# A change to a kernel

A Trainium2 kernel in Tile for eight cores. Each change is traced through the code before it is run; then its result is given, and at the end why.

## The inputs

From the reference program:

~~~python
kernel_name = 'mk_macaron_d1_jaxref_r4_72aa84'
~~~

The reference program's inputs, by name, type and shape, before any split over the cores:

~~~text
L0_attn_x: bfloat16 [8, 512, 512]
L0_attn_W_q: bfloat16 [512, 512]
L0_attn_W_k: bfloat16 [512, 128]
L0_attn_W_v: bfloat16 [512, 128]
L0_attn_W_o: bfloat16 [512, 512]
L0_ffn_w_gate: bfloat16 [512, 2048]
L0_ffn_w_up: bfloat16 [512, 2048]
L0_ffn_w_down: bfloat16 [2048, 512]
~~~

## The kernel

This version passes the check below.

~~~python
import numpy as np
import concourse.bass as bass
from concourse import mybir
BF = mybir.dt.bfloat16
F16 = mybir.dt.float16
F32 = mybir.dt.float32
I16 = mybir.dt.int16
U16 = mybir.dt.uint16
Alu = mybir.AluOpType
Act = mybir.ActivationFunctionType
AX = mybir.AxisListType.X
D, S, I = 512, 512, 2048
EPS = 1e-5
def input_shard_spec():
    return {"L0_attn_x": (("core_a", "core_b", "hbm"), None, None)}
def _tables():
    half = 16
    freqs = 1.0 / 10000.0 ** (np.arange(half, dtype=np.float32) / half)
    ang = np.arange(S, dtype=np.float32)[:, None] * freqs[None, :]
    cos, sin = np.cos(ang).astype(np.float32), np.sin(ang).astype(np.float32)
    c = np.zeros((32, S), np.float32)
    s = np.zeros((32, S), np.float32)
    c[0::2], c[1::2] = cos.T, cos.T
    s[0::2], s[1::2] = -sin.T, sin.T
    swap = np.zeros((128, 128), np.float32)
    for i in range(128):
        swap[i, i ^ 1] = 1.0
    r = np.float32(32.0 ** -0.25)
    return np.tile(c, (4, 1)) * r, np.tile(s, (4, 1)) * r, swap, np.eye(128, dtype=np.float32)
def kernel(tc, ins, outs):
    nc = tc.nc
    x_in = ins["L0_attn_x"]
    out = outs[0]
    V, A, G, PE = nc.vector, nc.scalar, nc.gpsimd, nc.tensor
    const = tc.sbuf_pool(name="const", bufs=1)
    work = tc.sbuf_pool(name="work", bufs=2)
    psum = tc.psum_pool(name="psum", bufs=1)
    with const as cp, work as wp, psum as pp, tc.manual_schedule():
        xb = [cp.tile([128, D], BF, name=f"xb{t}") for t in range(4)]
        xr = x_in[0].rearrange("(t p) d -> t p d", p=128)
        ctab, stab, swapm, eye = _tables()
        ident = cp.tile([128, 128], F16, name="ident")
        swp = cp.tile([128, 128], F16, name="swp")
        cos_t = cp.tile([128, S], F16, name="cos_t")
        sin_t = cp.tile([128, S], F16, name="sin_t")
        wg = [cp.tile([128, 4, 512], BF, name=f"wg{b}") for b in range(4)]
        wu = [cp.tile([128, 4, 512], BF, name=f"wu{b}") for b in range(4)]
        wd = [cp.tile([128, 4, 512], BF, name=f"wd{b}") for b in range(4)]
        wq = cp.tile([128, 4, 512], BF, name="wq")
        wk = cp.tile([128, 4, 128], BF, name="wk")
        wv = cp.tile([128, 4, 128], BF, name="wv")
        wo = cp.tile([128, 4, 512], BF, name="wo")
        gr = ins["L0_ffn_w_gate"].rearrange("(k p) i -> p k i", p=128)
        ur = ins["L0_ffn_w_up"].rearrange("(k p) i -> p k i", p=128)
        dr = ins["L0_ffn_w_down"].rearrange("(b p j) h -> b p j h", p=128, j=4)
        def ld_g(e, b):
            e.dma_start(out=wg[b][:], in_=gr[:, :, b * 512:(b + 1) * 512])
        def ld_u(e, b):
            e.dma_start(out=wu[b][:], in_=ur[:, :, b * 512:(b + 1) * 512])
        def ld_d(e, b):
            e.dma_start(out=wd[b][:], in_=dr[b])
        def ld_w(e, dst, name):
            e.dma_start(out=dst[:], in_=ins[name].rearrange("(k p) i -> p k i", p=128))
        sy, sc = nc.sync, nc.scalar
        sy.dma_start(out=xb[0][:], in_=xr[0])
        sc.dma_start(out=xb[1][:], in_=xr[1])
        G.dma_start(out=ident[:], in_=nc.inline_tensor(eye, name="eye_c")[:, :])
        ld_g(sy, 0)
        ld_u(sc, 0)
        sy.dma_start(out=xb[2][:], in_=xr[2])
        sy.dma_start(out=xb[3][:], in_=xr[3])
        ld_g(sy, 1)
        ld_u(sy, 1)
        ld_d(sy, 0)
        ld_g(sy, 2)
        ld_u(sy, 2)
        ld_d(sy, 1)
        ld_g(sy, 3)
        ld_u(sy, 3)
        ld_d(sy, 2)
        ld_d(sy, 3)
        ld_w(sy, wk, "L0_attn_W_k")
        ld_w(sy, wq, "L0_attn_W_q")
        ld_w(sy, wv, "L0_attn_W_v")
        ld_w(sy, wo, "L0_attn_W_o")
        G.dma_start(out=swp[:], in_=nc.inline_tensor(swapm, name="swap_c")[:, :])
        G.dma_start(out=cos_t[:], in_=nc.inline_tensor(ctab, name="cos_c")[:, :])
        G.dma_start(out=sin_t[:], in_=nc.inline_tensor(stab, name="sin_c")[:, :])
        nhalf = cp.tile([128, 1], F32, name="nhalf")
        G.memset(nhalf[:], -0.5)
        warm = cp.tile([128, 1], F32, name="warm")
        A.activation(warm[:], nhalf[:], Act.Silu)
        vv = cp.tile([128, 4, 4, 33], F16, name="vv")
        turn = [0]
        def bank(tag="sa"):
            return pp.tile([128, 512], F32, name=tag, tag=tag, bufs=4 if tag == "sa" else 2)
        def bank2():
            turn[0] = (turn[0] + 1) % 3
            tag = "sb" if turn[0] == 0 else "sa"
            return [bank(tag), bank(tag)]
        def acc_tile(i, shape):
            return pp.tile(shape, F32, name=f"acc{i}", tag=f"acc{i}", bufs=1)
        def ln_stats(src):
            st = wp.tile([128, 6], F32, name="bnst", tag="bnst", bufs=3)
            V.bn_stats(st[:], src)
            return src, st
        def ln_rstd(sv):
            src, st = sv
            mv = wp.tile([128, 2], F32, name="bnmv", tag="bnmv", bufs=3)
            rs = wp.tile([128, 2], F32, name="bnrs", tag="bnrs", bufs=3)
            V.bn_aggr(mv[:], st[:])
            V.tensor_scalar(rs[:, 0:1], mv[:, 1:2], EPS, None, Alu.add)
            G.tensor_tensor(rs[:, 1:2], rs[:, 0:1], nhalf[:], Alu.pow)
            return src, mv, rs
        def ln_norm(sv):
            src, mv, rs = sv
            xn = wp.tile([128, D], F16, name="xn", tag="xn", bufs=3)
            V.tensor_scalar(xn[:], src, mv[:, 0:1], rs[:, 1:2], Alu.subtract, Alu.mult)
            return xn
        def ln_a(*srcs):
            sv = [ln_stats(x) for x in srcs]
            sv = [ln_rstd(x) for x in sv]
            return [ln_norm(x) for x in sv]
        def t_tile(tag="sa"):
            return pp.tile([128, 4, 128], F16, name="tp", tag=tag, bufs={"sa": 4, "sb": 2}.get(tag, 1))
        def ln_b(xn, dstT, t, tag="sa"):
            tp = t_tile(tag)
            for k in range(4):
                PE.transpose(tp[:, k, :], xn[:, k * 128:(k + 1) * 128], ident[:])
            A.copy(dstT[:, :, t * 128:(t + 1) * 128], tp[:])
        class Ffn:
            def __init__(self, xT, c0, n, tanh=False):
                self.xT, self.c0, self.n, self.tanh = xT, c0, n, tanh
                self.s, self.hs = {}, {}
            def mm(self, ps, w, b, j0, js):
                n = self.n
                lw = w[b][:].rearrange("p k (c j) -> p k j c", j=4)
                for j in js:
                    for k in range(4):
                        PE.matmul(ps[:, j * n:(j + 1) * n], lhsT=lw[:, k, j0 + j, :],
                                  rhs=self.xT[:, k, self.c0:self.c0 + n], start=(k == 0), stop=(k == 3))
            def gu(self, b):
                n, J = self.n, 512 // self.n
                s16 = wp.tile([128, 4, n], F16, name="s16", tag="s16", bufs=3)
                u16 = wp.tile([128, 4, n], F16, name="u16", tag="u16", bufs=2)
                for j0 in range(0, 4, J):
                    gp, up = bank2()
                    self.mm(gp, wg, b, j0, range(J))
                    A.activation(s16[:, j0:j0 + J, :], gp[:].rearrange("p (j n) -> p j n", j=J), Act.Silu)
                    self.mm(up, wu, b, j0, range(J))
                    A.copy(u16[:, j0:j0 + J, :], up[:].rearrange("p (j n) -> p j n", j=J))
                self.s[b] = s16, u16
            def gu_steps(self, b):
                n = self.n
                s16 = wp.tile([128, 4, n], F16, name="s16", tag="s16", bufs=3)
                u16 = wp.tile([128, 4, n], F16, name="u16", tag="u16", bufs=2)
                self.s[b] = s16, u16
                gp = bank("sb")
                gv = gp[:].rearrange("p (j n) -> p j n", j=4)
                self.mm(gp, wg, b, 0, (0, 1))
                yield 1
                self.mm(gp, wg, b, 0, (2, 3))
                if self.tanh:
                    t16 = wp.tile([128, 4, n], F16, name="t16", tag="t16", bufs=1)
                    g16 = wp.tile([128, 4, n], F16, name="g16", tag="g16", bufs=1)
                    A.activation(t16[:], gv, Act.Tanh, scale=0.5)
                    A.copy(g16[:], gv)
                    G.tensor_tensor(t16[:], t16[:], g16[:], Alu.mult)
                    G.tensor_tensor(t16[:], t16[:], g16[:], Alu.add)
                else:
                    A.activation(s16[:], gv, Act.Silu)
                yield 1
                up = bank("sb")
                self.mm(up, wu, b, 0, (0, 1))
                yield 1
                self.mm(up, wu, b, 0, (2, 3))
                A.copy(u16[:], up[:].rearrange("p (j n) -> p j n", j=4))
                if self.tanh:
                    G.tensor_tensor(s16[:], t16[:], u16[:], Alu.mult)
                yield 1
            def sp(self, b, hmul=None):
                for _ in self.sp_steps(b, hmul):
                    pass
            def sp_steps(self, b, hmul=None):
                n = self.n
                s16, u16 = self.s.pop(b)
                if self.tanh:
                    h = s16
                else:
                    h = wp.tile([128, 4, n], F16, name="h", tag="h", bufs=2)
                    V.tensor_tensor(h[:], s16[:], u16[:], Alu.mult)
                ab = wp.tile([128, 7, n], F16, name="ab", tag="ab", bufs=2)
                V.tensor_single_scalar(ab[:, 0:4, :].bitcast(U16), h[:].bitcast(U16), 0x7FFF, Alu.bitwise_and)
                V.tensor_scalar(ab[:, 4:7, :].bitcast(I16), ab[:, 0:3, :].bitcast(I16), 1, None, Alu.add)
                yield 1
                mx = wp.tile([128, 2, 2, n], F16, name="mx", tag="mx", bufs=1)
                V.tensor_tensor(mx[:, 0], ab[:, 2:5:2, :], ab[:, 3:6:2, :], Alu.max)
                V.tensor_tensor(mx[:, 1], ab[:, 2:5:2, :], ab[:, 3:6:2, :], Alu.min)
                yield 1
                th = wp.tile([128, 2, 2, n], F16, name="th", tag="th", bufs=1)
                a0 = ab[:, 1:5, :]
                pr = bass.AP(a0.tensor, a0.offset, [list(a0.ap[0]), [2 * n, 2], [3 * n, 2], [1, n]])
                def bc(i):
                    return mx[:, i].unsqueeze(2).to_broadcast([128, 2, 2, n])
                V.tensor_tensor(th[:], pr, bc(0), Alu.min)
                yield 1
                V.tensor_tensor(th[:], th[:], bc(1), Alu.max)
                mk = wp.tile([128, 4, n], F16, name="mk", tag="mk", bufs=2)
                V.tensor_tensor(mk[:], ab[:, 0:4, :], th[:].rearrange("p a b n -> p (a b) n"), Alu.is_ge)
                hs = wp.tile([128, 4, n], F16, name="hs", tag="hs", bufs=4)
                (hmul or G).tensor_tensor(hs[:], mk[:], h[:], Alu.mult)
                self.hs[b] = hs
                yield 1
            def dn(self, b, accs):
                hs = self.hs.pop(b)
                for tt, acc in enumerate(accs):
                    for j in range(4):
                        PE.matmul(acc[:], lhsT=hs[:, j, tt * 128:(tt + 1) * 128], rhs=wd[b][:, j, :],
                                  start=(b == 0 and j == 0), stop=(b == 3 and j == 3))
        x1 = [cp.tile([128, D], F32, name=f"x1_{t}") for t in range(4)]
        x2 = [cp.tile([128, D], F32, name=f"x2_{t}") for t in range(4)]
        xT1 = cp.tile([128, 4, S], F16, name="xT1")
        xT2 = cp.tile([128, 4, S], F16, name="xT2")
        xT3 = xT1
        qT = [cp.tile([128, S], F16, name=f"qT{m}") for m in range(4)]
        kz = [cp.tile([128, S], F16, name=f"kz{g}") for g in range(4)]
        def rope_proj(dst, lw, c0):
            n = 256
            ps = bank()
            for k in range(4):
                PE.matmul(ps[:, 0:n], lhsT=lw(k), rhs=xT2[:, k, c0:c0 + n], start=(k == 0), stop=(k == 3))
            q16 = wp.tile([128, n], F16, name="q16", tag="q16", bufs=4)
            A.copy(q16[:], ps[:, 0:n])
            return q16, dst, c0
        def rope_fin(st):
            q16, dst, c0 = st
            n = 256
            ps = bank("sb")
            PE.matmul(ps[:, 0:n], lhsT=swp[:], rhs=q16[:], start=True, stop=True)
            t1 = wp.tile([128, n], F16, name="t1", tag="t1", bufs=2)
            t2 = wp.tile([128, n], F16, name="t2", tag="t2", bufs=2)
            G.tensor_tensor(t1[:], q16[:], cos_t[:, c0:c0 + n], Alu.mult)
            V.tensor_tensor(t2[:], ps[:, 0:n], sin_t[:, c0:c0 + n], Alu.mult)
            if dst is None:
                for g in range(4):
                    r = slice(32 * g, 32 * g + 32)
                    V.tensor_tensor(kz[g][r, c0:c0 + n], t1[r, :], t2[r, :], Alu.add)
            else:
                V.tensor_tensor(dst[:, c0:c0 + n], t1[:], t2[:], Alu.add)
        def k_proj(half):
            return rope_proj(None, lambda k: wk[:, k, :], half * 256)
        def q_proj(half, m):
            return rope_proj(qT[m], lambda k: wq[:, k, m * 128:(m + 1) * 128], half * 256)
        def v_proj(t):
            ps = bank()
            for k in range(4):
                PE.matmul(ps[:, 0:128], lhsT=xT2[:, k, t * 128:(t + 1) * 128], rhs=wv[:, k, :], start=(k == 0), stop=(k == 3))
            A.copy(vv[:, t, :, 0:32], ps[:, 0:128].rearrange("p (g d) -> p g d", g=4))
        def two():
            return [acc_tile(i, [128, 512]) for i in range(2)]
        def emit1(t0, acc):
            for i in range(2):
                V.scalar_tensor_tensor(x1[t0 + i][:], acc[i][:], 0.5, xb[t0 + i][:], Alu.mult, Alu.add)
            return ln_a(x1[t0][:], x1[t0 + 1][:])
        fa, fb = Ffn(xT1, 0, 256), Ffn(xT1, 256, 256)
        xn = ln_a(xb[0][:], xb[1][:])
        for t in range(2):
            ln_b(xn[t], xT1, t)
        fa.gu(0)
        xn = ln_a(xb[2][:], xb[3][:])
        for g in range(4):
            G.memset(kz[g][:], 0.0)
        G.memset(vv[:], 1.0)
        fa.sp(0)
        for t in range(2):
            ln_b(xn[t], xT1, 2 + t)
        fa.gu(1)
        fa.sp(1)
        fa.gu(2)
        acc = two()
        fa.dn(0, acc)
        fa.sp(2)
        fa.gu(3)
        fa.dn(1, acc)
        fa.sp(3)
        fb.gu(0)
        fa.dn(2, acc)
        fb.sp(0)
        fb.gu(1)
        fa.dn(3, acc)
        xn = emit1(0, acc)
        fb.sp(1)
        fb.gu(2)
        acc = two()
        fb.dn(0, acc)
        fb.sp(2)
        fb.gu(3)
        A.activation(warm[:], nhalf[:], Act.Exp)
        fb.dn(1, acc)
        for t in range(2):
            ln_b(xn[t], xT2, t)
        fb.sp(3, V)
        kp = k_proj(0)
        qp = [q_proj(0, m) for m in range(2)]
        fb.dn(2, acc)
        rope_fin(kp)
        v_proj(0)
        v_proj(1)
        fb.dn(3, acc)
        xn = emit1(2, acc)
        rope_fin(qp[0])
        qp += [q_proj(0, m) for m in range(2, 4)]
        for i in range(1, 4):
            rope_fin(qp[i])
        for t in range(2):
            ln_b(xn[t], xT2, 2 + t)
        kp = k_proj(1)
        v_proj(2)
        rope_fin(kp)
        v_proj(3)
        pend, av, o16 = {}, {}, {}
        cur = {}
        def score(t, m, g):
            if g == 0:
                cur["p"] = wp.tile([128, 4, 512], F16, name="p16", tag="p16", bufs=3)
                cur["n"] = wp.tile([128, 4], F32, name="nm", tag="nm", bufs=4)
            p16, nm = cur["p"], cur["n"]
            ps = bank()
            PE.matmul(ps[:], lhsT=qT[m][:, t * 128:(t + 1) * 128], rhs=kz[g][:], start=True, stop=True)
            V.tensor_reduce(nm[:, g:g + 1], ps[:], AX, Alu.max, negate=True)
            A.activation(p16[:, g, :], ps[:], Act.Exp, bias=nm[:, g:g + 1])
            if g == 3:
                pT = wp.tile([128, 16, 128], F16, name="pT", tag="pT", bufs=3)
                nc.sync.dma_start_transpose(pT[:], p16[:].rearrange("p g k -> p (g k)"))
                pend[t, m] = pT
        def av_steps(t, m):
            if m == 0:
                o16[t] = wp.tile([128, 16, 32], F16, name="o16", tag="o16", bufs=2)
            if m % 2 == 0:
                av[0] = acc_tile(1, [128, 8, 33])
            a = av[0]
            pT = pend.pop((t, m))
            for g in range(4):
                for kt in range(4):
                    PE.matmul(a[:, 4 * (m % 2) + g, :], lhsT=pT[:, 4 * g + kt, :], rhs=vv[:, kt, g, :],
                              start=(kt == 0), stop=(kt == 3))
                if g < 3:
                    yield 1
            if m % 2 == 1:
                rc = wp.tile([128, 8], F32, name="rc", tag="rc", bufs=2)
                V.reciprocal(rc[:], a[:, :, 32])
                V.tensor_tensor(o16[t][:, 4 * m - 4:4 * m + 4, :], a[:, :, 0:32],
                                rc[:].unsqueeze(2).to_broadcast([128, 8, 32]), Alu.mult)
            yield 1
        def fin_steps(t):
            tag = ("sb", "acc0", "sa", "sa")[t]
            tp = t_tile(tag)
            of = o16.pop(t)[:].rearrange("p h d -> p (h d)")
            for k in range(4):
                PE.transpose(tp[:, k, :], of[:, k * 128:(k + 1) * 128], ident[:])
            oT = wp.tile([128, 4, 128], F16, name="oT", tag="oT", bufs=2)
            A.copy(oT[:], tp[:])
            yield 1
            ps = acc_tile(0, [128, 512]) if tag == "acc0" else bank(tag)
            for k in range(4):
                PE.matmul(ps[:], lhsT=oT[:, k, :], rhs=wo[:, k, :], start=(k == 0), stop=(k == 3))
            yield 1
            V.tensor_tensor(x2[t][:], ps[:], x1[t][:], Alu.add)
            sv = ln_stats(x2[t][:])
            yield 1
            sv = ln_rstd(sv)
            yield 1
            xn = ln_norm(sv)
            yield 1
            ln_b(xn, xT3, t, tag)
        def q_steps(m):
            qp = q_proj(1, m)
            yield 1
            rope_fin(qp)
        yb = xb
        every = [cp.tile([128, 8, D], BF, name=f"every{t}") for t in range(4)]
        f2 = [Ffn(xT3, t * 128, 128, tanh=(t < 2)) for t in range(4)]
        acc2 = {}
        def emit2(t):
            V.scalar_tensor_tensor(yb[t][:], acc2[t][:], 0.25 if f2[t].tanh else 0.5, x2[t][:], Alu.mult, Alu.add)
        def fdn(t, b):
            if b == 0:
                acc2[t] = acc_tile(1 if t == 3 else 0, [128, 512])
            f2[t].dn(b, [acc2[t]])
            if b == 3:
                emit2(t)
        LAG = 2
        FIRST = 4 * (LAG + 6) + 2
        live, spq, dnq, at = [], [], [], {}
        def start(sub, g):
            at.setdefault(sub, []).append(g)
        def dn_steps(i):
            t, b = divmod(i, 4)
            if b == 0:
                acc2[t] = acc_tile(1 if t == 2 else 0, [128, 512])
            hs = f2[t].hs.pop(b)
            for j in range(4):
                PE.matmul(acc2[t][:], lhsT=hs[:, j, :], rhs=wd[b][:, j, :],
                          start=(b == 0 and j == 0), stop=(b == 3 and j == 3))
                if j < 3:
                    yield 1
            if b == 3:
                yield 1
                emit2(t)
                done.append(t)
        done = []
        for s in range(16):
            start(4 * (s + LAG), av_steps(s // 4, s % 4))
        for t in range(4):
            start(4 * (4 * t + 4 + LAG), fin_steps(t))
        for m in range(4):
            start(4 + 6 * m, q_steps(m))
        for u in range(16):
            start(FIRST + 4 * u, f2[u // 4].gu_steps(u % 4))
        sp_at = {FIRST + 4 * u + (8 if u < 8 else 4): u for u in range(7)}
        for u in range(7, 16):
            sp_at[FIRST + 4 * u + (7 if u == 7 else 5)] = u
        def run_sub(i):
            if i < 64:
                score(i // 16, i // 4 % 4, i % 4)
            live.extend(at.pop(i, []))
            if i in sp_at:
                u = sp_at.pop(i)
                spq.append((u, f2[u // 4].sp_steps(u % 4, V if u >= 8 else None)))
            for g in list(live):
                if not next(g, 0):
                    live.remove(g)
            for _ in range(len(spq)):
                u, g = spq[0]
                if not next(g, 0):
                    spq.pop(0)
                    dnq.append((i + 2 if u < 8 else i + 1, dn_steps(u)))
                    if not spq:
                        break
            if dnq and dnq[0][0] <= i and not next(dnq[0][1], 0):
                dnq.pop(0)
        OPEN = 76
        for i in range(OPEN):
            if i == FIRST + 32:
                A.activation(warm[:], nhalf[:], Act.Silu)
            run_sub(i)
        orr = out.rearrange("r (t p) d -> t p r d", p=128)
        with tc.collective(replica_groups=[list(range(8))], shared_outs=[e[:] for e in every], sems=4) as cc:
            incs = {}
            def send(t):
                incs[t] = cc.remote_dma_broadcast_einops(every[t][:], yb[t][:], remote_sem=cc.sems[t], repeat="R p f -> S p R f")
            def recv(t):
                cc.wait_inc(cc.sems[t], incs[t], acquire=[every[t][:]])
                nc.sync.dma_start(out=orr[t], in_=every[t][:])
            i, got = OPEN, {}
            while at or live or spq or dnq or sp_at:
                run_sub(i)
                for t in done:
                    if t not in incs:
                        send(t)
                        got[t] = i + 8
                for t in list(got):
                    if got[t] <= i and t < 2:
                        recv(t)
                        got.pop(t)
                i += 1
            for t in range(4):
                if t not in incs:
                    send(t)
            for t in sorted(set(got) | {3}):
                recv(t)
~~~

## The check

Each version is built for the chip and then run in the instruction-level simulator with its race detector on. The run must end, and the outputs must be finite and agree with the reference within bounds. A version can fail by a data race, a semaphore race, a deadlock, NaN or inf, wrong values, a read of memory that it has not written, or a refusal by the build. The simulator fills memory that was never written with NaN and refuses most reads of bytes that still belong to an earlier tile. Tile gives a tile its slot at its first write; tiles of one tag take their slots in the order in which the code first writes them, while other ready work may be reordered; a deadlock over slots is found when the kernel is built. The race detector takes semaphore waits and drains, with what follows from them, as order. Queue order serves between TensorE's matmuls and transposes, except in the row-tile case below; on another engine it does not order a compute instruction's write after an earlier compute instruction's read, whatever the distance. It also counts as data races, when nothing orders them, two engines on one PSUM bank and 32-partition quadrant, reads included; two matmuls from different row tiles of one tiling mode into one bank and quadrant; and two Pool instructions in which different Q7 cores both read or both write the same 16 partitions, the cores being counted from each operand's start partition. A wait on an engine's compute instruction covers its earlier compute instructions. Most reads of SBUF or PSUM bytes last written under another tensor's name are refused, padding included.

## Change 1, to the kernel above

~~~diff
--- before.py
+++ after.py
@@ -361,6 +361,7 @@
             oT = wp.tile([128, 4, 128], F16, name="oT", tag="oT", bufs=2)
             A.copy(oT[:], tp[:])
             yield 1
+            yield 1
             ps = acc_tile(0, [128, 512]) if tag == "acc0" else bank(tag)
             for k in range(4):
                 PE.matmul(ps[:], lhsT=oT[:, k, :], rhs=wo[:, k, :], start=(k == 0), stop=(k == 3))
@@ -372,7 +373,7 @@
             yield 1
             xn = ln_norm(sv)
             yield 1
-            ln_b(xn, xT3, t, tag)
+            ln_b(xn, xT3, t, "sa" if t else "sb")
         def q_steps(m):
             qp = q_proj(1, m)
             yield 1
@@ -410,9 +411,9 @@
                 done.append(t)
         done = []
         for s in range(16):
-            start(4 * (s + LAG), av_steps(s // 4, s % 4))
+            start(4 * (s + LAG) + (2 if s % 2 else 3), av_steps(s // 4, s % 4))
         for t in range(4):
-            start(4 * (4 * t + 4 + LAG), fin_steps(t))
+            start(16 * t + 27, fin_steps(t))
         for m in range(4):
             start(4 + 6 * m, q_steps(m))
         for u in range(16):
~~~

### Trace

1. Hunks in order:
 - `fin_steps` gains a second `yield 1` between `A.copy(oT[:], tp[:])` and the `wo` matmuls. It touches oT and tags sb, acc0, sa.
 - The last `ln_b` takes tag `"sa" if t else "sb"`. Since the tags were sb, acc0, sa, sa, only t=1 changes (acc0 to sa).
 - `av_steps` start at 4s+10 (odd s) or 4s+11 (even s) instead of 4s+8. They touch pT, acc1 and o16.
 - `fin_steps(t)` starts at 16t+27 instead of 16t+24.

2. Does a later av lose its pT? Tag pT has `bufs=3`. The transpose for s is written at sub 4s+3. av for even s makes its four steps at 4s+11..4s+14, and odd s at 4s+10..4s+13. The pT of s+3 is first written at 4s+15, inside `score`, one sub after the latest read. s=0: last read 14, reuse 15. s=1: last read 17, reuse 19. s=12: last read 62, reuse at 63. The reader always precedes the reuse in code, so the slot wait has no cycle.

3. Do the av halves keep acc1 in order? s=0 runs 11..14 and s=1 runs 14..17, so both act in sub 14. `live` is walked in append order, so s=0 finishes group 3 (all four kt) before s=1 opens group 4. By the Trainium skill's PSUM page a `first_mm` clears bits over the whole bank, so interleaved groups would break; here each group closes before the next begins, and finished data stays. `av[0]` is set at 11, read at 14, and replaced at 19. The V reads of `a` come at 17, before the new acc1 tile at 19. Middle: s=7 ends at 41, s=8 starts at 43. Last: s=14 at 67..70, s=15 at 70..73.

4. Is o16 ready for fin? o16[t] is completed by s=4t+3 at 16t+25, and fin pops it at 16t+27. At sub 27 av s=4 also sets `o16[1]`, a different key. Its first write comes at 33, with two buffers. Closed.

5. When does xT3 arrive? fin now has tp, an empty step, ps, add, rstd, norm, ln_b: offsets 0..6, so ln_b falls at 16t+33. `gu_steps` of u=4t starts at 34+16t. t=0: 33 against 34. t=1: 49 against 50. t=2: 65 against 66. t=3: 81 against 82. The margin is one sub each time and the write stands first in the code, so Tile sees the true dependency.

6. Does acc0 clash with acc2? fin(1): tp at 43, ps at 45, V add at 46. sp for u=0 begins at 42 and ends at the fifth call, 46, so dn is queued for 48. `acc2[0]` takes acc0 at 48, after the read at 46. An ln_b on acc0 at 49 would have fallen inside that accumulation; the new tag sa keeps it out. acc2[0] is emitted at 64 and acc2[1] starts at 65.

7. Does acc1 clash with acc2[2]? dn of u=4 runs 65..68, u=5 69..72, u=6 73..76. sp of u=7 ends at 72, so its dn may run from 74 but starts after u=6, at 77..81. u=8 then takes acc1 at 82. av s=15 reads acc1 last at 73. No overlap.

8. Can sa or sb run out? fin(0) holds sb at 27, 29..30 and 33; gu's first sb tile comes at 34, and the last rope_fin on sb is at 23 (q_steps m=3). sa has four slots. Each score uses and ends its tile within one sub, and fin's ps spans one sub boundary (61 to 62 for t=2). At most two are open, and ln_b's tile at 49 closes in its own sub. The F16 tile is 1 KiB, fully written by four transposes before the copy.

9. What moved into the collective? fin(3) starts at 75, so its wo matmuls, add, `G.tensor_tensor(... Alu.pow)` at 79 and ln_b now follow `send(0)` at 76. They are local, and send(0) reads yb[0], emitted at 64. The internals of the send are not printed; no printed wait depends on the moved work in a circle. The last DMA transpose is still issued at 63 and is consumed by 73, before OPEN.

10. Remaining: oT, xn, bnst, bnmv and bnrs have one fin alive at a time (7 subs out of 16), so their slots suffice. Operands keep their shapes and engines.

11. The riskiest changes are pT reuse at 4s+15 and xT3 at 16t+33, each closed by one sub, and acc0, closed by `"sa" if t else "sb"`. No failure was found; the forecast is a pass.

Verdict before the run: it passes the check (chance of passing: 91 in 100).

### Result

The version passed the check.

## Why change 1 passed

A near version deadlocked:

~~~text
concourse.bass_interp.DeadlockException: Deadlock detected!
Tile tp_1669 (needed by I-1670, InstMatmult from kernel.py::129) is waiting for a slot of tag 'acc0' of pool 'psum' (bufs=1); all of that tag's slots are held by acc0_1663.
If the tiles on a line above must be live at the same time, raise bufs= for their tag or give some of them another tag.
Core 0, ins I-1671, InstMatmult from kernel.py::129 deadlocked waiting for instruction I-1670, InstMatmult from kernel.py::129 to start in instruction I-1671
Core 0, ins I-1672, InstMatmult from kernel.py::129 deadlocked waiting for instruction I-1670, InstMatmult from kernel.py::129 to start in instruction I-1672
[cut]
~~~

From that version to this one:

~~~diff
--- before.py
+++ after.py
@@ -374,5 +374,5 @@
             xn = ln_norm(sv)
             yield 1
-            ln_b(xn, xT3, t, tag)
+            ln_b(xn, xT3, t, "sa" if t else "sb")
         def q_steps(m):
             qp = q_proj(1, m)
~~~

The tightest place is `acc0`, a `bufs=1` tag. `fin_steps(1)` now starts at sub 43, puts its `wo` product there at 45, and `V.tensor_tensor(x2[t][:], ps[:], x1[t][:], Alu.add)` reads it at 46. `acc2[0]` takes the slot at 48 and keeps it until `emit2(0)` at 64. The new start of `fin_steps` and the extra `yield 1` bring fin(1)'s closing `ln_b` to sub 49, between the first and second matmul of that accumulation, since `run_sub` walks `live` before `dnq`.

The near version still passed `tag`, `"acc0"` for t=1. Its message names `tp_1669` waiting for `acc0_1663`; the holder is `acc2[0]`, the last tile of that tag that the code first writes, at 48, before this `ln_b` at 49. The transposes would stand on TensorE's queue ahead of the matmuls that must finish before the slot is freed. The message shows I-1671 and I-1672 waiting for I-1670 to start. This slot rule comes from the message and the code.

`ln_b(xn, xT3, t, "sa" if t else "sb")` moves the tile to a four-slot tag whose tiles retire without the accumulation. In the kernel before the change, fin(1) started at 40, so `ln_b` on `acc0` fell at 45, before 48.

On a chip. No chip run of this version is shown, and a pass in the simulator leaves that open.

The trace in hindsight. Step 6 decided it: `acc0` is read at 46, taken at 48, and an `ln_b` there at 49 "would have fallen inside that accumulation", which is the near version's deadlock. The recounts agree: pT of s=0 is last read at 14 and reused at 15; xT3 is written at 16t+33 and read at 16t+34; sp of u=7 ends at 72 because the loop steps `spq[0]` twice at 71 and 72; u=8 takes `acc1` at 82. Step 9 rested partly on the send's unprinted internals; the pass settles that doubt for the simulator.

To carry over. When generator steps are shifted in time, recount for every `bufs=1` PSUM tag where each new tile is first written against the span of the accumulation holding the slot, late uses such as a closing transpose included.
